# A change to a kernel

A Trainium2 kernel in raw Bass. Each change is traced through the code before it is run; then its result is given, and at the end why.

## The inputs

From the reference program:

~~~python
kernel_name = 'mk_seq_postln_d2_jaxref_r8_070d94'
~~~

The reference program's inputs, by name, type and shape:

~~~text
L0_attn_x: float32 [1, 2048, 128]
L0_attn_Wq: float32 [128, 1024]
L0_attn_Wk: float32 [128, 1024]
L0_attn_Wv: float32 [128, 1024]
L0_attn_Wo: float32 [1024, 128]
L0_attn_bo: float32 [128]
L0_ffn_W1: float32 [512, 128]
L0_ffn_b1: float32 [512]
L0_ffn_W2: float32 [128, 512]
L0_ffn_b2: float32 [128]
L1_attn_qkv_w: float32 [192, 128]
L1_attn_qkv_alpha: float32 [192, 1]
L1_attn_bias_q: float32 [1, 16, 1, 1]
L1_attn_bias_k: float32 [1, 16, 1, 1]
L1_attn_q_alpha: float32 [1, 16, 1, 1]
L1_attn_q_zp: float32 [1, 16, 1, 1]
L1_attn_k_alpha: float32 [1, 16, 1, 1]
L1_attn_k_zp: float32 [1, 16, 1, 1]
L1_attn_v_alpha: float32 [1, 16, 1, 1]
L1_attn_v_zp: float32 [1, 16, 1, 1]
L1_attn_attn_alpha: float32 [1, 16, 1, 1]
L1_attn_attn_zp: float32 [1, 16, 1, 1]
L1_attn_proj_w: float32 [128, 64]
L1_attn_proj_b: float32 [128]
L1_attn_proj_alpha: float32 [128, 1]
L1_ffn_Wg: float32 [128, 16]
L1_ffn_bg: float32 [16]
L1_ffn_W1: float32 [16, 128, 512]
L1_ffn_b1: float32 [16, 512]
L1_ffn_W2: float32 [16, 512, 128]
L1_ffn_b2: float32 [16, 128]
~~~

## The kernel

This version passes the check below. Parts that the changes do not touch are left out, as marked.

~~~python
from contextlib import ExitStack
import numpy as np
import concourse.bass as bass
from concourse import mybir
F32 = mybir.dt.float32
F16 = mybir.dt.float16
BF16 = mybir.dt.bfloat16
I32 = mybir.dt.int32
U32 = mybir.dt.uint32
ALU = mybir.AluOpType
ACT = mybir.ActivationFunctionType
AX = mybir.AxisListType.X
P = 128
S = 2048
D = 128
TILES = S // P
HEADS = 16
HD = 64
PAIRS = HEADS // 2
GROUPS = TILES // 4
RAW_MASK = -8e9
EXP_SCALE = 1.0 / 8.0
VW = 2 * HD + 1
VSTRIDE = VW + 1
ACC = HD + 2
BUFS = 3
# ... lines 27 to 33 stand in the diff
class Unit:
    def __init__(self, index, head, within, turn):
        self.index, self.head, self.turn = index, head, turn
        self.slot = head % 3
        self.group, key_pair = SHAPES[within]
        self.first = key_pair == 0
        self.last = key_pair == 2 * self.group + 1
        first = 2 * key_pair
        r = [max(0, j - 4 * self.group) for j in (first, first + 1)]
        second = 512 if r[0] == 0 else (4 - r[0]) * P
        self.keys = [(first, r[0], 0), (first + 1, r[1], second)]
        self.width = second + (4 - r[1]) * P
        self.rider = None
SHAPES = [(g, k) for g in range(GROUPS) for k in range(2 * g + 2)]
UNITS_OF_HEAD = len(SHAPES)
PAIR_UNITS = 2 * UNITS_OF_HEAD
def all_units():
    order = [(head, g) for g in range(GROUPS) for head in range(2)]
    order += [(head, g) for head in range(2, HEADS) for g in range(GROUPS)]
    units = []
    for turn, (head, g) in enumerate(order):
        units += [Unit(len(units) + k, head, g * (g + 1) + k, turn) for k in range(2 * g + 2)]
    return units
UNITS = all_units()
NU = len(UNITS)
LAST = {u.head: u.index for u in UNITS}
class Job:
    def __init__(self, kind, pair, group=0, blocks=()):
        self.kind, self.pair, self.group, self.blocks = kind, pair, group, blocks
        self.first = self.last = False
        self.ride = None
def max_jobs(pair, g):
    jobs = [Job("max", pair, g, [(r, c, 0, 512)]) for c in range(g) for r in range(4)]
    jobs.append(Job("max", pair, g, [(3, g, 0, 4 * P)]))
    jobs.append(Job("max", pair, g, [(0, g, 0, P), (2, g, P, 3 * P)]))
    jobs.append(Job("max", pair, g, [(1, g, 0, 2 * P)]))
    jobs[0].first = jobs[-1].last = True
    return jobs
def pair_jobs(pair):
# ... lines 73 to 80 stand in the diff
    v = [Job("v", 0, c) for c in range(2)]
# ... lines 82 to 133 stand in the diff
            return kept.enter_context(nc.sbuf_tensor(name, shape, dt))
        def sb(name, shape, dt=F32):
            return ctx.enter_context(nc.sbuf_tensor(name, shape, dt))
        self.psum = kept.enter_context(nc.psum_tensor("psum", [P, 8, 512], F32))
        self.heads_out = keep("heads_out", [P, TILES, HEADS * HD])
        self.ident = keep("ident", [P, P])
        self.ident16 = keep("ident16", [P, P], F16)
        self.wo = keep("wo", [P, PAIRS, D])
        self.ffn_w1 = keep("ffn_w1", [P, 4, D])
        self.ffn_w2 = keep("ffn_w2", [P, 4 * D])
        self.ffn_b1 = keep("ffn_b1", [P, 4])
        self.xt_hi = sb("xt_hi", [P, S], F16)
        self.xt_lo = sb("xt_lo", [P, S], F16)
        self.w_hi = sb("w_hi", [P, 3, HEADS * HD], F16)
        self.w_lo = sb("w_lo", [P, 3, HEADS * HD], F16)
        self.corner = sb("corner", [P, 2, P], BF16)
        self.identb, self.mask_ik = self.corner[:, 0, :], self.corner[:, 1, :]
        self.half = sb("half", [P, 2, 2, P], BF16)
        self.mask_ki = sb("mask_ki", [P, P], BF16)
        self.kq = sb("kq", [P, 4, S], F16)
        self.kq_hi, self.kq_lo = self.kq[:, 0:2, :], self.kq[:, 2:4, :]
        self.high = [sb(f"high{i}", [P, 2, S], F16) for i in range(3)]
        self.mixed = [sb(f"mixed{i}", [HD + 1, 2, S], F16) for i in range(3)]
        self.v = [sb(f"v{i}", [P, TILES, VSTRIDE], F16) for i in range(4)]
        self.part_max = sb("part_max", [P, 2, 2, 4, 4])
        self.neg_max = sb("neg_max", [P, 2, 2, 4], F16)
        self.shift = sb("shift", [8, GROUPS, P], F16)
        self.prob = [sb(f"prob{i}", [P, 1024])[:] for i in range(PROB_RING)]
        self.prob_hi = [sb(f"prob_hi{i}", [P, 1024], F16) for i in range(HI_RING)]
        self.prob_lo = [sb(f"prob_lo{i}", [P, 1024], F16) for i in range(LOW_RING)]
        self.inv_sum = sb("inv_sum", [P, 2, 4])
        self.x = [self.prob[b].rearrange("p (t d) -> p t d", d=D) for b in range(2)]
        self.buf = [self.psum[:, 2 * b:2 * b + 2, :].rearrange("p b n -> p (b n)") for b in range(BUFS)]
        self.acc = [self.psum[:, 6 + b, 0:4 * ACC].rearrange("p (t n) -> p t n", n=ACC) for b in range(2)]
def attention(nc, m, ins, early, sem):
    wraw = m.heads_out
    x_loaded = [sem(f"x_loaded{b}") for b in range(4)]
    first_w, rest_w = sem("first_w"), [sem(f"rest_w{t}") for t in range(3)]
    consts, halves, ones = sem("consts"), sem("halves"), sem("ones")
    x_turned, xt_high, xt_low = sem("x_turned"), sem("xt_high"), sem("xt_low")
    w_high, w_low = sem("w_high"), sem("w_low")
    full = [sem(f"buf_full{b}") for b in range(BUFS)]
    free = [sem(f"buf_free{b}") for b in range(BUFS)]
    high_done = sem("high_done")
    spread = [[sem(f"spread{i}{c}") for c in range(4)] for i in range(3)]
    neg_max_ready = sem("neg_max_ready")
    ride_full, ride_placed = sem("ride_full"), sem("ride_placed")
    low_dve, low_pool = sem("low_dve"), sem("low_pool")
# ... lines 182 to 185 left out
    def on_pool(u):
        return u.index < NU - END
    def lows(index):
        mine = [on_pool(u) for u in UNITS[:index + 1]]
        return sum(mine), len(mine) - sum(mine)
    def wait_low(engine, index):
        by_pool, by_dve = lows(index)
        if on_pool(UNITS[index]):
# ... lines 194 to 196 left out
    def spread_count(head):
        return (head // 3 + 1) * CHUNK
    with nc.Block() as block:
        @block.tensor
        def _(pe):
            def take(what):
                if what.turns > 0:
                    pe.wait_ge(free[what.buf], what.turns)
                if what.after is not None:
                    pe.wait_ge(ride_placed, what.after.ride + 1)
                return m.buf[what.buf]
            def turn_x(job):
                b = job.group
# ... lines 210 to 215 left out
            def kq(job):
                out = take(job)
                if job.pair == 0:
                    pe.wait_ge(xt_low, job.group + 1)
                    pe.wait_ge(w_low, 1)
                elif job.pair == 1:
                    pe.wait_ge(w_low, 4)
                c = slice(job.group * 512, (job.group + 1) * 512)
                w = slice(job.pair * P, (job.pair + 1) * P)
# ... lines 225 to 229 left out
                last.then_inc(full[job.buf], 1)
            def values(job):
                out = take(job)
                if job.pair == 0:
                    pe.wait_ge(xt_low, 2 * job.group + 2)
                    pe.wait_ge(w_low, 2)
                w = slice(job.pair * P, (job.pair + 1) * P)
                for t in range(8):
                    tok = slice((8 * job.group + t) * P, (8 * job.group + t + 1) * P)
# ... lines 239 to 242 left out
                last.then_inc(full[job.buf], 1)
            def maxima(job):
                out = take(job)
                g = job.group
                if job.first:
                    pe.wait_ge(high_done, KQ[job.pair, g].place + 1)
                if job.first and job.pair == 0 and g == 0:
                    pe.wait_ge(halves, 64)
                for n, (r, c, col, width) in enumerate(job.blocks):
                    q = slice((4 * g + r) * P, (4 * g + r + 1) * P)
                    k = slice(c * 512, c * 512 + width)
                    for side in range(2):
                        rows = slice(side * HD, (side + 1) * HD)
                        o = out[:, side * 512 + col:side * 512 + col + width]
                        last = pe.matmul(o, m.kq_hi[rows, 1, q], m.kq_hi[rows, 0, k], start=(n == 0), stop=(c < g),
                                         skip_group_check=True)
                    if c == g:
                        for h in range(2):
                            for side in range(2):
                                end = side * 512 + col + width
                                rows = slice(side * HD, (side + 1) * HD)
                                last = pe.matmul(out[:, end - P:end], m.half[rows, h, 0, :], m.half[rows, h, 1, :],
                                                 start=False, stop=(h == 1), skip_group_check=True)
                last.then_inc(full[job.buf], 1)
            def turn_shift(job):
                out = take(job)
                pe.wait_ge(neg_max_ready, 4 * job.pair + job.group + 1)
                pe.wait_ge(consts, 8)
                pe.matmul(out[0:8, 0:P], m.neg_max[:, job.group % 2, :, :].rearrange("p a r -> p (a r)"), m.ident16[:],
                          start=True, stop=True).then_inc(full[job.buf], 1)
            def run(job):
                if job.kind == "x":
                    turn_x(job)
                elif job.kind == "kq":
                    kq(job)
                elif job.kind == "v":
                    values(job)
                elif job.kind == "max":
                    maxima(job)
                else:
                    turn_shift(job)
            def scores(u):
                out = take(u)
                if u.first:
                    pe.wait_ge(spread[u.slot][u.group], spread_count(u.head))
                    if u.group == 0 and u.head < 3:
                        pe.wait_ge(ones, u.head + 1)
                k_hh, q_hl = m.high[u.slot][:, 0, :], m.high[u.slot][:, 1, :]
                q_hm, k_l1 = m.mixed[u.slot][:, 0, :], m.mixed[u.slot][:, 1, :]
                for j, r, col in u.keys:
                    n = (4 - r) * P
                    o = out[:, col:col + n]
                    keys = slice(j * P, (j + 1) * P)
                    queries = slice((4 * u.group + r) * P, (4 * u.group + 4) * P)
                    pe.matmul(o, k_hh[:, keys], q_hl[:, queries], start=True, stop=False)
                    if j >= 4 * u.group:
                        pe.matmul(o[:, 0:P], m.identb, m.mask_ki[:], start=False, stop=False)
                    last = pe.matmul(o, k_l1[:, keys], q_hm[:, queries], start=False, stop=True)
                last.then_inc(full[u.buf], 1)
                if u.rider is not None:
                    job = u.rider
                    pe.wait_ge(neg_max_ready, 4 * job.pair + job.group + 1)
                    pe.matmul(out[0:8, 512:512 + P], m.neg_max[:, job.group % 2, :, :].rearrange("p a r -> p (a r)"),
# ... lines 306 to 311 stand in the diff
                    pe.wait_ge(xt_low, 4)
                hi, lo = m.prob_hi[u.index % HI_RING], m.prob_lo[u.index % LOW_RING]
                acc, v = m.acc[u.turn % 2], m.v[u.head % 4]
                for j, first, col in u.keys:
                    for r in range(first, 4):
                        c = slice(col + (r - first) * P, col + (r - first + 1) * P)
                        end = j == 4 * u.group + r
                        pe.matmul(acc[:, r, 0:HD + 1], hi[:, c], v[:, j, HD:VW], start=(j == 0 and r == 0), stop=False,
                                  skip_group_check=True)
                        pe.matmul(acc[:, r, 0:HD], hi[:, c], v[:, j, 0:HD], start=False, stop=False,
                                  skip_group_check=True)
                        last = pe.matmul(acc[:, r, 0:HD + 1], lo[:, c], v[:, j, HD:VW], start=False, stop=end,
                                         skip_group_check=True)
                last.then_inc(weighed, 1)
            pe.wait_ge(consts, 4)
            for job in PLAN[-1]:
                run(job)
# ... lines 329 to 338 stand in the diff
        @block.scalar
        def _(act):
            def turn_high(job):
                b = job.group
                act.wait_ge(x_turned, b + 1)
                act.activation(m.xt_hi[:, b * 512:(b + 1) * 512], m.psum[:, 6 + b % 2, :], ACT.Copy).then_inc(xt_high, 1)
            def kq_high(job):
                c = slice(job.group * 512, (job.group + 1) * 512)
                if job.pair > 0:
                    for head in (2 * job.pair - 2, 2 * job.pair - 1):
                        act.wait_ge(spread[head % 3][job.group], spread_count(head))
                act.wait_ge(full[job.buf], job.turns + 1)
                act.activation(m.kq_hi[:, :, c], m.buf[job.buf].rearrange("p (b n) -> p b n", b=2), ACT.Copy)\
                    .then_inc(high_done, 1)
            def v_high(job):
                src = m.buf[job.buf].rearrange("p (t d) -> p t d", d=P)
                tiles = slice(8 * job.group, 8 * job.group + 8)
                act.wait_ge(full[job.buf], job.turns + 1)
                for side in range(2):
                    head = 2 * job.pair + side
                    if head > 3:
                        act.wait_ge(weighed, LAST[head - 4] + 1)
                    last = act.activation(m.v[head % 4][:, tiles, HD:2 * HD], src[:, :, side * HD:(side + 1) * HD], ACT.Copy)
                last.then_inc(high_done, 1)
            def high(jobs):
                for job in jobs:
                    if job.kind == "x":
                        turn_high(job)
                    elif job.kind == "kq":
                        kq_high(job)
                    elif job.kind == "v":
                        v_high(job)
            def exponents(u):
                i = u.index
                src = m.buf[u.buf][:, 0:u.width]
                act.wait_ge(full[u.buf], u.turns + 1)
                if i >= HI_RING:
                    act.wait_ge(weighed, i - HI_RING + 1)
                act.activation(m.prob_hi[i % HI_RING][:, 0:u.width], src, ACT.Exp, scale=EXP_SCALE)
                if i >= PROB_RING:
                    wait_low(act, i - PROB_RING)
                act.activation(m.prob[i % PROB_RING][:, 0:u.width], src, ACT.Exp, scale=EXP_SCALE)\
                    .then_inc(free[u.buf], 1)
            def rest_high(t):
                c = slice(P if t < 2 else 0, HEADS * HD)
                act.wait_ge(rest_w[t], 16)
                act.activation(m.w_hi[:, t, c], wraw[:, t, c], ACT.Copy).then_inc(w_high, 1)
            for t, n in enumerate(("L0_attn_Wk", "L0_attn_Wq")):
                act.dma_start(wraw[:, t, 0:P], ins[n][:, 0:P]).then_inc(first_w, 16)
            act.dma_start(wraw[:, 2, :], ins["L0_attn_Wv"]).then_inc(rest_w[2], 16)
            for t, n in enumerate(("L0_attn_Wk", "L0_attn_Wq")):
                act.dma_start(wraw[:, t, P:HEADS * HD], ins[n][:, P:HEADS * HD]).then_inc(rest_w[t], 16)
            act.wait_ge(first_w, 32)
            act.activation(m.w_hi[:, 0:2, 0:P], wraw[:, 0:2, 0:P], ACT.Copy).then_inc(w_high, 1)
            cut = PLAN[-1].index(KQ[0, 0])
            high(PLAN[-1][:cut])
            rest_high(2)
            high(PLAN[-1][cut:-1])
            rest_high(0)
            high(PLAN[-1][-1:])
# ... lines 399 to 406 stand in the diff
                b = job.group
                c = slice(b * 512, (b + 1) * 512)
                dve.wait_ge(xt_high, b + 1)
                dve.tensor_tensor(m.xt_lo[:, c], m.psum[:, 6 + b % 2, :], m.xt_hi[:, c], ALU.subtract).then_inc(xt_low, 1)
            def kq_low(job):
                c = slice(job.group * 512, (job.group + 1) * 512)
                dve.wait_ge(high_done, job.place + 1)
                dve.tensor_tensor(m.kq_lo[:, :, c], m.buf[job.buf].rearrange("p (b n) -> p b n", b=2), m.kq_hi[:, :, c],
                                  ALU.subtract).then_inc(free[job.buf], 1)
            def v_low(job):
                src = m.buf[job.buf].rearrange("p (t d) -> p t d", d=P)
                tiles = slice(8 * job.group, 8 * job.group + 8)
                dve.wait_ge(high_done, job.place + 1)
                for side in range(2):
                    v = m.v[(2 * job.pair + side) % 4]
                    last = dve.tensor_tensor(v[:, tiles, 0:HD], src[:, :, side * HD:(side + 1) * HD], v[:, tiles, HD:2 * HD],
                                             ALU.subtract)
                last.then_inc(free[job.buf], 1)
            def maxima(job):
                g = job.group
                src = m.buf[job.buf].rearrange("p (b n) -> p b n", b=2)
                dve.wait_ge(full[job.buf], job.turns + 1)
                for r, c, col, width in job.blocks:
                    last = dve.tensor_reduce(m.part_max[:, g % 2, :, r, c:c + 1], src[:, :, col:col + width], AX, ALU.max)
                last.then_inc(free[job.buf], 1)
                if job.last:
                    dve.wait_ge(free[job.buf], job.turns + 1)
                    dve.tensor_reduce(m.neg_max[:, g % 2, :, :], m.part_max[:, g % 2, :, :, 0:g + 1], AX, ALU.max,
                                      negate=True).then_inc(neg_max_ready, 1)
            def place_shift(job):
                if job.pair > 0:
                    for head in (2 * job.pair - 2, 2 * job.pair - 1):
                        dve.wait_ge(spread[head % 3][job.group], spread_count(head))
                if job.ride is None:
                    dve.wait_ge(full[job.buf], job.turns + 1)
                    dve.tensor_copy(m.shift[:, job.group, :], m.buf[job.buf][0:8, 0:P]).then_inc(free[job.buf], 1)
# ... lines 443 to 452 stand in the diff
                        kq_low(job)
                    elif job.kind == "v":
                        v_low(job)
                    elif job.kind == "max":
                        maxima(job)
                    else:
                        place_shift(job)
            def low(u):
                i = u.index
                dve.wait_ge(free[u.buf], u.turns + 1)
                if i >= LOW_RING:
                    dve.wait_ge(weighed, i - LOW_RING + 1)
                c = slice(0, u.width)
                dve.tensor_tensor(m.prob_lo[i % LOW_RING][:, c], m.prob[i % PROB_RING][:, c], m.prob_hi[i % HI_RING][:, c],
                                  ALU.subtract).then_inc(low_dve, 1)
            def invert(u):
                dve.wait_ge(weighed, u.index + 1)
                dve.reciprocal(m.inv_sum[:, u.turn % 2, :], m.acc[u.turn % 2][:, :, HD]).then_inc(inv_ready, 1)
            def normalise(u):
                out = m.heads_out[:, 4 * u.group:4 * u.group + 4, u.head * HD:(u.head + 1) * HD]
                dve.wait_ge(inv_ready, u.turn + 1)
                dve.tensor_tensor(out, m.acc[u.turn % 2][:, :, 0:HD],
# ... lines 475 to 493 stand in the diff
            normalise(UNITS[NU - 1])
        @block.gpsimd
        def _(pool):
            pool.memset(m.ident[:], 0.0).then_inc(consts, 1)
            pool.memset(m.corner[:, 1, :], 0.0).then_inc(consts, 1)
            pool.memset(m.mask_ki[:], 0.0).then_inc(consts, 1)
            pool.wait_ge(consts, 3)
            pool.affine_select(out=m.ident[:], in_=m.ident[:], compare_op=ALU.not_equal, fill=1.0,
                               base=0, pattern=[[-1, P]], channel_multiplier=1).then_inc(consts, 1)
            pool.affine_select(out=m.corner[:, 1, :], in_=m.corner[:, 1, :], compare_op=ALU.is_ge, fill=RAW_MASK,
                               base=0, pattern=[[-1, P]], channel_multiplier=1).then_inc(consts, 1)
            pool.affine_select(out=m.mask_ki[:], in_=m.mask_ki[:], compare_op=ALU.is_ge, fill=RAW_MASK,
                               base=0, pattern=[[1, P]], channel_multiplier=-1).then_inc(consts, 1)
            pool.wait_ge(consts, 4)
            pool.tensor_scalar(m.identb, m.ident[:], 1.0, None, ALU.mult).then_inc(consts, 1)
            pool.tensor_scalar(m.ident16[:], m.ident[:], 1.0, None, ALU.mult).then_inc(consts, 1)
            def low_weights(count, t, c):
                pool.wait_ge(w_high, count)
                pool.tensor_tensor(m.w_lo[:, t, c], wraw[:, t, c], m.w_hi[:, t, c], ALU.subtract).then_inc(w_low, 1)
            low_weights(1, slice(0, 2), slice(0, P))
            for v in m.v:
                pool.memset(v[:, :, 2 * HD:VW], 1.0).then_inc(consts, 1)
            pool.wait_ge(w_low, 1)
            pool.wait_ge(consts, 12)
            pool.wait_ge(ones, 1)
            for n in (1, 2):
                pool.memset(m.mixed[n][HD:HD + 1, 1, :], 1.0).then_inc(ones, 1)
                pool.wait_ge(ones, n + 1)
            low_weights(2, 2, slice(0, HEADS * HD))
            low_weights(3, 0, slice(P, HEADS * HD))
            low_weights(4, 1, slice(P, HEADS * HD))
            for u in UNITS:
                if not on_pool(u):
                    continue
                i = u.index
                pool.wait_ge(free[u.buf], u.turns + 1)
                if i >= LOW_RING:
                    pool.wait_ge(weighed, i - LOW_RING + 1)
                c = slice(0, u.width)
                pool.tensor_tensor(m.prob_lo[i % LOW_RING][:, c], m.prob[i % PROB_RING][:, c], m.prob_hi[i % HI_RING][:, c],
                                   ALU.subtract).then_inc(low_pool, 1)
        @block.sync
        def _(sp):
            def send_kq(head, c):
                i, side = head % 3, head % 2
                at, rows, done = slice(c * 512, (c + 1) * 512), slice(side * HD, (side + 1) * HD), spread[head % 3][c]
                sp.dma_start(m.high[i][0:HD, :, at], m.kq[rows, 0:2, at]).then_inc(done, 16)
                sp.dma_start(m.high[i][HD:P, :, at], m.kq[rows, 0:4:3, at]).then_inc(done, 16)
                sp.dma_start(m.mixed[i][0:HD, :, at], m.kq[rows, 1:3, at]).then_inc(done, 16)
            def send_shift(head, g):
                i, side = head % 3, head % 2
                sp.dma_start(m.mixed[i][HD:HD + 1, 0, g * 512:(g + 1) * 512].rearrange("a (r n) -> a r n", n=P),
                             m.shift[4 * side:4 * side + 4, g, :]).then_inc(spread[i][g], 16)
            def scored(head):
                u = UNITS[LAST[head]]
                sp.wait_ge(full[u.buf], u.turns + 1)
            def send(head, job):
                if job.ride is None:
                    sp.wait_ge(free[job.buf], job.turns + 1)
                else:
                    sp.wait_ge(ride_placed, job.ride + 1)
                if head > 2:
                    scored(head - 3)
                if job.kind == "kq":
                    send_kq(head, job.group)
                else:
                    send_shift(head, job.group)
            for b in range(4):
                src = ins["L0_attn_x"][:, 512 * b:512 * b + 512, :].rearrange("a (t p) d -> p (a t) d", p=P)
                sp.dma_start(m.x[b // 2][:, 4 * (b % 2):4 * (b % 2) + 4, :], src).then_inc(x_loaded[b], 16)
            sp.wait_ge(consts, 7)
            for side in range(2):
# ... lines 566 to 572 stand in the diff
                    sp.dma_start(m.ffn_w1[:], ins["L0_ffn_W1"].rearrange("(a p) n -> p a n", p=P)).then_inc(early, 16)
# ... lines 574 to 586 stand in the diff
FT = FF // P
Q1 = 64
H1 = 4
SCALE1 = H1 ** -0.5
EXPERTS = 16
CAP = S // EXPERTS
ROW = D + 1
YE = 4
SLOTS = 8
G = 512
PARAMS = ["L1_attn_bias_q", "L1_attn_bias_k", "L1_attn_q_alpha", "L1_attn_k_alpha", "L1_attn_v_alpha",
          "L1_attn_q_zp", "L1_attn_k_zp", "L1_attn_v_zp", "L1_attn_attn_alpha", "L1_attn_attn_zp"]
BQ, BK, QA, KA, VA, QZ, KZ, VZ, AA, AZ = range(10)
class Chain:
    def __init__(self, engine, sem, base=0):
        self.engine, self.sem, self.base, self.count = engine, sem, base, 0
    def mark(self, instruction):
        instruction.then_inc(self.sem, 1)
        self.count += 1
    def wait(self):
        self.engine.wait_ge(self.sem, self.base + self.count)
    def step(self, instruction):
        self.mark(instruction)
        self.wait()
def moments(dve, c, stats, mv):
    c.mark(dve.tensor_tensor(mv[:, :, 0:2], stats[:, :, 1:3], stats[:, :, 4:6], ALU.add))
    c.step(dve.tensor_tensor(mv[:, :, 2:3], stats[:, :, 1:2], stats[:, :, 4:5], ALU.subtract))
    c.step(dve.scalar_tensor_tensor(mv[:, :, 3:4], mv[:, :, 2:3], 0.25, mv[:, :, 2:3], ALU.mult, ALU.mult))
    c.mark(dve.tensor_scalar(mv[:, :, 0:1], mv[:, :, 0:1], 0.5, None, ALU.mult))
    c.step(dve.scalar_tensor_tensor(mv[:, :, 1:2], mv[:, :, 1:2], 1.0 / D, mv[:, :, 3:4], ALU.mult, ALU.add))
class Tail:
    def __init__(self, nc, m, ctx):
        def sb(name, shape, dt=F32):
            return ctx.enter_context(nc.sbuf_tensor(name, shape, dt))
        self.nc = nc
        self.ew1 = sb("ew1", [P, SLOTS, FF])
        self.ew2 = sb("ew2", [P, SLOTS, FT, D])
        self.eb2 = sb("eb2", [P, EXPERTS, D])
        self.x2 = sb("x2", [P, TILES, D])
        self.stats = sb("e_stats", [P, TILES, 6])
        self.mv = sb("e_mv", [P, TILES, 4])
        self.var = sb("e_var", [P, TILES])
        self.dev = sb("e_dev", [P, TILES])
        self.rstd = sb("e_rstd", [P, TILES])
        self.shift = sb("e_shift", [P, TILES])
        self.wg = sb("e_wg", [P, EXPERTS])
        self.x2t = sb("x2t", [P, 2, S], F16)
# ... lines 634 to 641 left out
        self.free = m.heads_out[:].rearrange("p t n -> p (t n)")
        self.x3t = self.free[:, 3 * S:4 * S]
        self.x3 = self.free[:, 5 * S:5 * S + TILES * ROW].rearrange("p (a n) -> p a n", n=ROW)
# ... lines 645 to 658 left out
def layer0_rest(nc, m, t, ins, early, sem):
# ... lines 660 to 710 left out
    def pair(name):
        return [sem(f"{name}0"), sem(f"{name}1")]
    dev_asked, dev_done = pair("dev_asked"), pair("dev_done")
    x_ready = pair("x_ready")
    x_hi_done, x_lo_done, x1b_done = pair("x_hi_done"), pair("x_lo_done"), sem("x1b_done")
    x_turned, xt_done = pair("x_turned"), pair("xt_done")
# ... lines 717 to 720 left out
    LAST = GROUPS - 1
# ... lines 722 to 726 left out
    with nc.Block() as block:
        @block.sync
        def _(sp):
            with nc.allow_non_contiguous_dma("small parameters, once"):
# ... lines 731 to 742 left out
                loads += [(t.row[:, i, :], ins[n].rearrange("a h b c -> (a b c) h")) for i, n in enumerate(PARAMS)]
# ... lines 744 to 750 left out
        def _(pe):
# ... lines 752 to 776 left out
            def turn_x(g, n):
# ... lines 778 to 783 left out
                elif n == 1:
                    pe.wait_ge(xt_done[0], 2)
                for a, x in enumerate((x_hi[n], x_lo[n])):
# ... lines 787 to 871 left out
            range_product(LAST)
        @block.scalar
        def _(act):
# ... lines 875 to 939 left out
        def _(dve):
# ... lines 941 to 1011 left out
            extremes(LAST)
# ... lines 1013 to 1017 left out
        def _(pool):
# ... lines 1019 to 1021 left out
            def step(i):
                nonlocal count
# ... lines 1024 to 1026 left out
            for k, (w, q) in enumerate(((m.ffn_w1[:].rearrange("p a n -> p (a n)"), w1q), (m.ffn_w2[:], w2q))):
# ... lines 1028 to 1056 left out
class Front:
# ... lines 1058 to 1067 left out
    def scale(self, dve, c):
# ... lines 1069 to 1071 left out
        dve.scalar_tensor_tensor(t.shift[:], t.mv[:, :, 0], -1.0, t.rstd[:], ALU.mult, ALU.mult)\
            .then_inc(self.scale_ready, 1)
    def on_act(self, act):
# ... lines 1075 to 1078 left out
        for g in range(GROUPS + 1):
            if g < GROUPS:
                for k in range(4 * g, 4 * g + 4):
                    last = act.activation(t.x3[:, k, 0:D], t.x2[:, k, :], ACT.Identity, scale=t.rstd[:, k:k + 1],
                                          bias=t.shift[:, k:k + 1])
# ... lines 1084 to 1100 left out
def attention1_check(nc, m, t, sem):
# ... lines 1102 to 1107 left out
    empty = t.free[:, 0:TILES * ROW].rearrange("p (a n) -> p a n", n=ROW)
    zero_done, filled = sem("c_zero"), sem("c_filled")
    t.rows_in = nc.dram_tensor("expert_rows", (S, ROW), F32, kind="Internal").ap()
    t.rows_out = nc.dram_tensor("expert_out", (S, D), F32, kind="Internal").ap()
    full, chain, asked, expd = (sem("c_full"), sem("c_chain"), sem("c_asked"), sem("c_exp"))
    with nc.Block() as block:
        @block.tensor
        def _(pe):
# ... lines 1116 to 1120 left out
        def _(dve):
# ... lines 1122 to 1159 left out
        def _(pool):
# ... lines 1161 to 1166 left out
        def _(sp):
# ... lines 1168 to 1172 left out
        def _(act):
# ... lines 1174 to 1176 left out
def attention1_general(nc, m, t, sem):
    sb = t.sb
    qt = t.free[0:Q1, 0:3 * S].rearrange("p (a n) -> p a n", n=S)
# ... lines 1180 to 1191 left out
    e = t.free[:, 3 * S:4 * S]
    at = t.free[:, 4 * S:5 * S]
# ... lines 1194 to 1205 left out
    with nc.Block() as block:
        @block.gpsimd
        def _(pool):
            taken = pool.value_load(t.bad[0:1, 0:1], min_val=0, max_val=1)
            with pool.If(taken):
                pool.memset(seln[:], 1.0).then_inc(pool_done, 1)
                pool.wait_ge(pool_done, 1)
                pool.affine_select(out=sel[:], in_=seln[:], compare_op=ALU.is_ge, fill=0.0, base=0,
                                   pattern=[[-H1, HEADS]], channel_multiplier=1).then_inc(pool_done, 1)
                pool.wait_ge(pool_done, 2)
                pool.affine_select(out=sel[:], in_=sel[:], compare_op=ALU.is_ge, fill=0.0, base=H1 - 1,
                                   pattern=[[H1, HEADS]], channel_multiplier=-1).then_inc(pool_done, 1)
        @block.tensor
        def _(pe):
            taken = pe.value_load(t.bad[0:1, 0:1], min_val=0, max_val=1)
            with pe.If(taken):
# ... lines 1222 to 1245 left out
                with pe.Fori(0, HEADS) as h:
                    with pe.Fori(0, TILES) as i:
# ... lines 1248 to 1258 left out
                        for k in range(TILES):
                            last = pe.matmul(m.psum[:, 0, 0:H1], at[:, k * P:(k + 1) * P],
# ... lines 1261 to 1270 left out
        def _(act):
# ... lines 1272 to 1279 left out
        def _(dve):
            taken = dve.value_load(t.bad[0:1, 0:1], min_val=0, max_val=1)
            with dve.If(taken):
# ... lines 1283 to 1325 left out
                with dve.Fori(0, HEADS) as h:
                    with dve.Fori(0, TILES) as i:
# ... lines 1328 to 1342 left out
                        c.step(dve.tensor_copy(at[:], flat(4)))
# ... lines 1344 to 1363 left out
def experts(nc, m, t, ins, out, sem):
    sb = t.sb
    r = sb("e_r", [P, TILES, D])
    x3, stats, mv, var, dev, rstd, shift = t.x3, t.stats, t.mv, t.var, t.dev, t.rstd, t.shift
# ... lines 1368 to 1370 left out
    top = sb("e_top", [P, TILES, 8])
# ... lines 1372 to 1389 left out
    back = t.free[:, S:2 * S].rearrange("p (a n) -> p a n", n=D)
# ... lines 1391 to 1412 left out
    with nc.Block() as block:
        @block.sync
        def _(sp):
# ... lines 1416 to 1434 left out
        def _(pool):
# ... lines 1436 to 1439 left out
            pool.affine_select(out=tri[:], in_=onesb[:], compare_op=ALU.is_ge, fill=0.0, base=0,
# ... lines 1441 to 1452 left out
        def _(act):
# ... lines 1454 to 1470 left out
            for g in range(GROUPS):
# ... lines 1472 to 1474 left out
                for k in range(4 * g, 4 * g + 4):
                    last = act.activation(r[:, k, :], r[:, k, :], ACT.Identity, scale=rstd[:, k:k + 1],
                                          bias=shift[:, k:k + 1])
                last.then_inc(out_ready, 1)
        @block.tensor
        def _(pe):
            def count(g):
# ... lines 1482 to 1484 left out
                for k in range(4 * g + 3):
                    first = max(0, k + 1 - 4 * g)
                    last = pe.matmul(out[:, first * EXPERTS:], onesb[:],
                                     hot[:, k:k + 1, :].broadcast_to([P, 4 - first, EXPERTS]),
# ... lines 1489 to 1528 left out
        def _(dve):
            c = Chain(dve, chain)
            def choose(g):
# ... lines 1532 to 1534 left out
                for k in range(4 * g, 4 * g + 4):
                    c.mark(dve.max(top[:, k, :], logit[:, k, :]))
                c.wait()
                for k in range(4 * g, 4 * g + 4):
                    c.mark(dve.max_index(topi[:, k, :], top[:, k, :], logit[:, k, :]))
                dve.tensor_tensor(lm[:, s, :], logit[:, s, :], top[:, s, 0:1].broadcast_to([P, 4, EXPERTS]),
# ... lines 1541 to 1546 left out
            def place(g):
                s = tiles(g)
                dve.wait_ge(counted, g + 1)
                dve.wait_ge(hot_ready, g + 1)
                c.step(dve.tensor_tensor(cnt[:, s, :], count_bank[g % 2].rearrange("p (a n) -> p a n", n=EXPERTS), hot[:, s, :], ALU.mult))
                c.step(dve.tensor_reduce(pos[:, s], cnt[:, s, :], AX, ALU.add))
                c.mark(dve.tensor_scalar(keep[:, s], pos[:, s], float(CAP), None, ALU.is_le))
                c.step(dve.tensor_scalar(slot[:, s], idx[:, s], float(CAP), 2.0 * S - 1.0, ALU.mult, ALU.add))
                c.step(dve.tensor_tensor(slot[:, s], slot[:, s], pos[:, s], ALU.add))
                c.step(dve.scalar_tensor_tensor(slot[:, s], keep[:, s], -2.0 * S, slot[:, s], ALU.mult, ALU.add))
                dve.tensor_copy(slotu[:, s], slot[:, s]).then_inc(slots_ready, 1)
            dve.wait_ge(consts, 3)
            choose(0)
            for g in range(GROUPS):
                if g + 1 < GROUPS:
                    choose(g + 1)
                place(g)
# ... lines 1564 to 1583 left out
            def finish(g):
                dve.wait_ge(last_dev, g + 1)
                c.step(dve.reciprocal(rstd[:, tiles(g)], dev[:, tiles(g)]))
                dve.scalar_tensor_tensor(shift[:, tiles(g)], mv[:, tiles(g), 0], -1.0, rstd[:, tiles(g)], ALU.mult,
# ... lines 1588 to 1597 left out
def build(nc, ins, out):
    with ExitStack() as kept:
        def sem(name):
            return kept.enter_context(nc.semaphore(name))
        with ExitStack() as ctx:
            m = Memory(nc, kept, ctx)
            early = sem("early")
            attention(nc, m, ins, early, sem)
        t = Tail(nc, m, kept)
# ... lines 1607 to 1612 left out
def kernel(**inputs):
# ... lines 1614 to 1617 left out
    for name in INPUTS:
        a = np.ascontiguousarray(inputs[name])
        arrays[f"in_{name}"] = a
        ins[name] = nc.dram_tensor(f"in_{name}", a.shape, mybir.dt.from_np(a.dtype), kind="ExternalInput").ap()
    out = nc.dram_tensor("out_x", (1, S, D), F32, kind="ExternalOutput").ap()
# ... lines 1623 to 1625 left out
~~~

## The check

Each version is built for the chip and then run in the instruction-level simulator with its race detector on. The run must end, and the outputs must be finite and agree with the reference within bounds. A version can fail by a data race, a semaphore race, a deadlock, NaN or inf, wrong values, a read of memory that it has not written, or a refusal by the build. The simulator fills memory that was never written with NaN and refuses most reads of bytes that still belong to an earlier tile.

## Change 1, to the kernel above

~~~diff
--- before.py
+++ after.py
@@ -27,7 +27,7 @@
 HI_RING = 4
 LOW_RING = 3
 PROB_RING = 3
-CAUGHT_UP = 17
+FIRST = (14, 28)
 BEYOND = 3
 END = 34
 KQ_DMAS = 3
@@ -73,8 +73,13 @@
     kq = [Job("kq", pair, c) for c in range(4)]
     v = [Job("v", pair, c) for c in range(2)]
     top = [max_jobs(pair, g) for g in range(GROUPS)]
-    return (kq[0:1] + top[0][:-1] + kq[1:2] + top[0][-1:] + top[1][:-2] + kq[2:3] + top[1][-2:] + top[2][:-2]
-            + kq[3:4] + top[2][-2:] + v + top[3])
+    return (kq[0:2] + top[0] + top[1][:-4] + kq[2:3] + top[1][-4:] + top[2][:-4]
+            + kq[3:4] + top[2][-4:] + v + top[3])
+def spread_jobs(plan, jobs, begin, end):
+    at = [begin + k * (end - begin) // len(jobs) for k in range(len(jobs))]
+    for h, job in zip(at, jobs):
+        plan[h].append(job)
+    return at
 def first_jobs(plan):
     x = [Job("x", 0, b) for b in range(4)]
     kq = [Job("kq", 0, c) for c in range(4)]
@@ -82,52 +87,71 @@
     top = [max_jobs(0, g) for g in range(GROUPS)]
     shift = [Job("shift", 0, g) for g in range(GROUPS)]
     plan[-1] = x[0:2] + kq[0:1] + top[0] + x[2:4] + shift[0:1] + kq[1:2]
-    plan[0] = top[1][0:4] + kq[2:3]
-    plan[1] = v[0:1] + top[1][4:7]
-    plan[2] = top[2][0:2] + shift[1:2] + top[2][2:3]
-    rest = top[2][3:7] + kq[3:4] + top[2][7:] + top[3][0:1] + shift[2:3] + top[3][1:2]
-    for k, job in enumerate(rest):
-        plan[3 + k * 6 // len(rest)].append(job)
-    plan[9] = v[1:2] + top[3][2:3]
-    for k, job in enumerate(top[3][3:]):
-        plan[10 + k * 6 // len(top[3][3:])].append(job)
-    plan[16] = shift[3:4]
+    spread_jobs(plan, top[1][0:3] + kq[2:3] + top[1][3:5] + v[0:1] + top[1][5:7], 0, 4)
+    plan[4] = top[2][0:1] + shift[1:2] + top[2][1:3]
+    spread_jobs(plan, top[2][3:5] + kq[3:4] + top[2][5:] + top[3][0:1] + shift[2:3] + top[3][1:2], 5, FIRST[0])
+    spread_jobs(plan, v[1:2] + top[3][2:] , FIRST[0], FIRST[1])
+    plan[FIRST[1] + 1] += shift[3:4]
+    return FIRST[1]
 def job_plan():
-    plan = {i: [] for i in range(-1, NU)}
-    first_jobs(plan)
-    begin = CAUGHT_UP
+    plan = {h: [] for h in range(-1, 2 * NU)}
+    begin = first_jobs(plan)
     for pair in range(1, PAIRS):
         jobs = pair_jobs(pair)
-        end = pair * PAIR_UNITS + BEYOND
-        for k, job in enumerate(jobs):
-            at = begin + k * (end - begin) // len(jobs)
-            plan[at].append(job)
+        end = 2 * (pair * PAIR_UNITS + BEYOND)
+        for at, job in zip(spread_jobs(plan, jobs, begin, end), jobs):
             if job.kind == "max" and job.last:
-                carrier = next(u for u in UNITS[at + 3:] if u.last and u.rider is None)
+                carrier = next(u for u in UNITS[at // 2 + 3:] if u.last and u.rider is None)
                 assert carrier.index < pair * PAIR_UNITS + job.group * (job.group + 1) - 1
                 carrier.rider = Job("shift", pair, job.group)
         begin = end
     return plan
 PLAN = job_plan()
 def place_all():
-    order = [job for job in PLAN[-1] if job.kind != "x"] + UNITS[0:2]
-    for i in range(NU):
-        order += PLAN[i]
+    free, made = [0] * BUFS, [0] * BUFS
+    holder = [None] * BUFS
+    clock = {"pe": 0, "act": 0, "dve": 0}
+    riders = halved = 0
+    keys = {}
+    def place(what, fill, reader, drain):
+        nonlocal riders
+        b = min(range(BUFS), key=lambda b: (max(free[b], clock["pe"]), free[b]))
+        what.buf, what.turns = b, made[b]
+        what.after = holder[b].rider if isinstance(holder[b], Unit) else None
+        made[b] += 1
+        holder[b] = what
+        clock["pe"] = max(clock["pe"], free[b]) + fill
+        clock[reader] = max(clock[reader], clock["pe"] + 500) + drain
+        free[b] = clock[reader]
+        if isinstance(what, Unit) and what.rider is not None:
+            what.rider.ride, what.rider.buf = riders, b
+            riders += 1
+    def run(jobs):
+        nonlocal halved
+        for job in jobs:
+            if job.kind == "max":
+                width = sum(width for _, _, _, width in job.blocks)
+                place(job, width + 500, "dve", 5 * width + 200)
+            elif job.kind == "shift":
+                place(job, 200, "dve", 500)
+            elif job.kind in ("kq", "v"):
+                place(job, 3072, "act", 2400)
+                free[job.buf] = clock["dve"] = max(clock["dve"], clock["act"]) + 2800
+                job.place = halved
+                halved += 1
+                keys[job.kind, job.pair, job.group] = job
+    run(PLAN[-1])
+    for i in range(-2, NU):
+        if i >= 0:
+            run(PLAN[2 * i])
         if i + 2 < NU:
-            order.append(UNITS[i + 2])
-    riders = 0
-    for n, what in enumerate(order):
-        what.buf, what.turns = n % BUFS, n // BUFS
-        before = order[n - BUFS] if n >= BUFS else None
-        what.after = before.rider if isinstance(before, Unit) else None
-        if isinstance(what, Unit) and what.rider is not None:
-            what.rider.ride, what.rider.buf = riders, what.buf
-            riders += 1
-    halved = [what for what in order if isinstance(what, Job) and what.kind in ("kq", "v")]
-    for n, job in enumerate(halved):
-        job.place = n
-    return {(job.pair, job.group): job for job in halved if job.kind == "kq"}
-KQ = place_all()
+            place(UNITS[i + 2], 2 * UNITS[i + 2].width, "act", 4 * UNITS[i + 2].width + 400)
+        if i >= 0:
+            run(PLAN[2 * i + 1])
+        if i > 0:
+            clock["pe"] += UNITS[i - 1].width * 5 // 3
+    return tuple({(pair, group): job for (kind, pair, group), job in keys.items() if kind == name} for name in ("kq", "v"))
+KQ, VALUES = place_all()
 class Memory:
     def __init__(self, nc, kept, ctx):
         def keep(name, shape, dt=F32):
@@ -306,6 +330,9 @@
                               m.ident16[:], start=True, stop=True).then_inc(ride_full, 1)
             def weigh(u):
                 wait_low(pe, u.index)
+                if u.first and u.group % 2 == 0:
+                    job = VALUES[u.head // 2, u.group // 2]
+                    pe.wait_ge(free[job.buf], job.turns + 1)
                 if u.first and u.turn > 1:
                     pe.wait_ge(acc_free, u.turn - 1)
                 elif u.first:
@@ -329,10 +356,12 @@
             scores(UNITS[0])
             scores(UNITS[1])
             for i in range(NU):
-                for job in PLAN[i]:
+                for job in PLAN[2 * i]:
                     run(job)
                 if i + 2 < NU:
                     scores(UNITS[i + 2])
+                for job in PLAN[2 * i + 1]:
+                    run(job)
                 if i > 0:
                     weigh(UNITS[i - 1])
             weigh(UNITS[NU - 1])
@@ -399,8 +428,10 @@
             rest_high(1)
             for i in range(NU):
                 exponents(UNITS[i])
+                if i > 1:
+                    high(PLAN[2 * i - 3])
                 if i > 0:
-                    high(PLAN[i - 1])
+                    high(PLAN[2 * i - 2])
         @block.vector
         def _(dve):
             def turn_low(job):
@@ -443,10 +474,8 @@
                 else:
                     dve.wait_ge(ride_full, job.ride + 1)
                     dve.tensor_copy(m.shift[:, job.group, :], m.buf[job.buf][0:8, 512:512 + P]).then_inc(ride_placed, 1)
-            def run(jobs, kinds):
+            def run(jobs):
                 for job in jobs:
-                    if job.kind not in kinds:
-                        continue
                     if job.kind == "x":
                         turn_low(job)
                     elif job.kind == "kq":
@@ -475,19 +504,16 @@
                                   m.inv_sum[:, u.turn % 2, :].unsqueeze(2).broadcast_to([P, 4, HD]), ALU.mult)\
                     .then_inc(acc_free, 1)
             dve.memset(m.mixed[0][HD:HD + 1, 1, :], 1.0).then_inc(ones, 1)
-            run(PLAN[-1], ("x", "kq", "v", "max", "shift"))
+            run(PLAN[-1])
             for i in range(NU):
                 if not on_pool(UNITS[i]):
                     low(UNITS[i])
                 if i > 1 and UNITS[i - 2].last:
                     invert(UNITS[i - 2])
-                if i < CAUGHT_UP:
-                    run(PLAN[i], ("kq", "v", "max", "shift"))
-                else:
-                    run(PLAN[i - 1] if i > CAUGHT_UP else [], ("kq", "v"))
-                    run(PLAN[i], ("max", "shift"))
+                run(PLAN[2 * i])
                 if i + 2 < NU and UNITS[i + 2].rider is not None:
                     place_shift(UNITS[i + 2].rider)
+                run(PLAN[2 * i + 1])
                 if i > 1 and UNITS[i - 2].last:
                     normalise(UNITS[i - 2])
             invert(UNITS[NU - 1])
@@ -566,7 +592,7 @@
                 for h in range(2):
                     sp.dma_start(m.half[side * HD:(side + 1) * HD, h, :, :], m.corner[h * HD:(h + 1) * HD, :, :])\
                         .then_inc(halves, 16)
-            kept = [[], []]
+            kept = {}
             for i in range(-1, NU):
                 if i == PAIR_UNITS:
                     sp.dma_start(m.wo[:], ins["L0_attn_Wo"].rearrange("(a p) n -> p a n", p=P)).then_inc(early, 16)
@@ -574,13 +600,20 @@
                     sp.dma_start(m.ffn_w2[:], ins["L0_ffn_W2"]).then_inc(early, 16)
                     with nc.allow_non_contiguous_dma("one small vector, once"):
                         sp.dma_start(m.ffn_b1[:], ins["L0_ffn_b1"].rearrange("(a p) -> p a", p=P)).then_inc(early, 16)
-                made = [job for job in PLAN[i] if job.kind in ("kq", "shift")]
+                made = [job for job in (PLAN[2 * i] if i >= 0 else PLAN[-1]) if job.kind in ("kq", "shift")]
                 if 0 <= i < NU - 2 and UNITS[i + 2].rider is not None:
                     made.append(UNITS[i + 2].rider)
-                for side in range(2):
-                    kept[side] += [(2 * job.pair + side, job) for job in made]
-                    while kept[side] and (kept[side][0][0] < 3 or i >= LAST[kept[side][0][0] - 3] - 1):
-                        send(*kept[side].pop(0))
+                if i >= 0:
+                    made += [job for job in PLAN[2 * i + 1] if job.kind in ("kq", "shift")]
+                for job in made:
+                    for head in (2 * job.pair, 2 * job.pair + 1):
+                        jobs = kept.setdefault(head, [])
+                        jobs.append(job)
+                        while jobs and (head < 3 or i >= LAST[head - 3] - 1):
+                            send(head, jobs.pop(0))
+                for head, jobs in kept.items():
+                    while jobs and (head < 3 or i >= LAST[head - 3] - 1):
+                        send(head, jobs.pop(0))
 ROUND = 12582912.0
 EPS = 1e-5
 FF = 512
~~~

### Trace

1. Hunks in order.
 - `CAUGHT_UP` goes and `FIRST = (14, 28)` comes.
 - `pair_jobs`, `first_jobs` and `job_plan` reorder jobs onto half steps, keyed -1 to 2*NU-1, and choose rider carriers.
 - `place_all` picks a PSUM buffer by a modelled clock instead of `n % BUFS`, setting `buf`, `turns`, `after`, `ride`, `place`; it also returns `VALUES`.
 - `weigh` gains a wait on `free[job.buf]` for the values job.
 - PE runs `PLAN[2i]`, `scores(i+2)`, `PLAN[2i+1]`, `weigh(i-1)`.
 - ACT runs `exponents(i)`, `PLAN[2i-3]`, `PLAN[2i-2]`.
 - DVE runs all kinds in plan order, with the rider between the halves.
 - SP keeps one backlog per head.

2. Constants: `UNITS_OF_HEAD` = 2+4+6+8 = 20, `PAIR_UNITS` = 40, NU = 320. The last pair ends at half step 2*(280+3) = 566, below 640, so every `plan[h]` exists. No operand or SBUF tensor is added.

3. Does ACT meet its jobs in the order PE makes them? PE has scores(i), `PLAN[2(i-2)+1]`, weigh(i-3), `PLAN[2(i-1)]`, scores(i+1). ACT has exponents(i), `PLAN[2i-3]`, `PLAN[2i-2]`, exponents(i+1). These agree. At i=1 ACT takes `PLAN[0]`, at i=2 `PLAN[1]` and `PLAN[2]`. Nothing is skipped or repeated, and `job.place` follows the same order, so `high_done` counts fit.

4. Does `place_all` walk PE's order? It runs `PLAN[-1]`, places units 0 and 1 at i=-2,-1, then `PLAN[2i]`, unit i+2, `PLAN[2i+1]`. This matches, so `turns` per buffer counts the fills. Every fill waits `free[buf] >= turns`, and each fill yields one free increment, by ACT for a unit and by DVE for a job. Increments from two engines on one semaphore are therefore chained through PE; no wait is met by a stray one.

5. Could free buffer choice put a fill behind its own successor? Worst case: `PLAN[2i+1]` takes the buffer of scores(i+2). exponents(i+2) needs `weighed` of unit i-2 (PE step i-1) and the low of unit i-1. On DVE that low is at the start of step i-1; on Pool it needs the weighing of unit i-4. All were issued earlier. A kq in `PLAN[2i+1]` is drained after exponents(i+2), whose scores PE has issued. No cycle.

6. Riders: the carrier is a `u.last` unit with r = 2,3, width 256+128 = 384, so ACT reads only the first bank, while the rider writes columns 512 to 639 in the second. The next holder waits `ride_placed` through `after`, which `place` takes from the true holder. If `PLAN[2i+1]` takes that buffer, DVE places the rider before that half. That closes the bank conflict question.

7. First plan by hand. Nine jobs over 0..4 land at k*4//9: kq2 (k=3) in `PLAN[1]`, v0 (k=6) in `PLAN[2]`, last of top[1] (k=8) in `PLAN[3]`. `PLAN[4]` has shift1, before scores(4) at step 2. Its `neg_max_ready` 2 comes from DVE step 1. The next twelve go from 5: kq3 at 6, last of top[2] at 11, shift2 at 12, with scores(12) at step 10. Then fourteen go over 14..27, and shift3 is in `PLAN[29]`; scores(24) is at step 22. In `PLAN[29]` shift3 precedes pair 1's kq1.

8. Does PE read V before it is written? weigh(0) is at step 1 after `PLAN[2]` and waits for v0's free. v0's high follows exponents(2), and scores(2) was issued at step 0, so this cannot hang. Group 1 reads tiles 0 to 7, covered by v0. Group 2 of head 0 begins at unit 12, weighed at step 13; v1 is in `PLAN[14]`, step 7. The ones columns precede `w_low` 2, for which `values` waits after Pool's `consts` 12.

9. Pair 1: begin 28, end 86, 42 jobs. Last maxima k = 4,12,24,41 fall at 33,44,61,84; carriers are 23,31,39,45. The assertion bounds are 39,41,45,51, all met. Pair 2: 86 to 166 gives 93,108,131,164 with carriers 51,59,71,85 against 79,81,85,91. Later pairs repeat this shifted by 40 units.

10. Is `neg_max[g % 2]` overwritten before PE reads it? Pair 1's g0 is placed at DVE step 21, and g2's maximum comes at step 30; g1 is placed at 29, g3's maximum at 42. Pair 2's g0 maximum at 46 follows g2's placement at 37, and its g1 maximum at 54 follows g3's at 43. Placement waits for PE's rider matmul, so the order is explicit.

11. `kq` reuse: pair 1's kq0 at 28 follows the last pair 0 maxima at 27 in PE order, and ACT waits its `full`. `kq_high` also waits `spread` of both earlier heads. Head 3's sends are released at `LAST[0]-1` = 30, while pair 2's kq0 is at step 43. Each later odd head is released similarly early. The first max of group 1 in pair 1 (k=5, half 34) follows kq1 (29); group 2 has k=13 against 8, group 3 k=27 against 20.

12. V reuse: pair 2's v falls at halves 133 and 135, ACT near step 67, waiting on `LAST[0]` = 31 and `LAST[1]` = 39; heads 4 and 5 start at unit 80. Closed both ways.

13. SP: within a step it takes `PLAN[2i]`, the rider, `PLAN[2i+1]`, as DVE does. A kq of `PLAN[2i+1]` needs exponents(i+2); scores(i+2) needs only sends of earlier places. A backlog released at `LAST[h-3]-1` is for head h, while scores(i+2) then opens head h-2 (for the interleaved heads, something earlier), so neither waits for the other. Slot reuse passes `scored(head - 3)`, which follows PE's own spread wait. The dict's lists, not its keys, change in the last loop.

14. Weighing: the riskiest new access is PE's read of V now that round-robin turns no longer imply its readiness, and the added `pe.wait_ge(free[job.buf], job.turns + 1)` covers it. Buffer reuse is covered by `take`, and shift reuse by `spread`. Bodies left out are unaffected by the printed hunks. No fault was reached; the forecast is a pass, the residual risk being an ordering cycle in a late pair.

Verdict before the run: it passes the check (chance of passing: 86 in 100).

### Result

The version passed the check. It also gave the right result on a Trainium2 chip.

## Why change 1 passed

A near version failed with a data race:

~~~text
RaceCondition: Single-core race (core 0)
READ(v0) without proper synchronization with prior op WRITE(v0) which is DVE instruction #20, but this READ is only synchronized with DVE instructions through #19.
Prior Instruction I-12967 : DVE TensorTensor wait:S[high_done]>=4 out=[dt.float16@v0_set:[[2080, 128], [130, 8], [1, 64]]] in=[dt.float32@psum_set:[[4096, 128], [128, 8], [1, 64]], dt.float16@v0_set+64:[[2080, 128], [130, 8], [1, 64]]] op=AluOpType.subtract 
[cut]
~~~

From that version to this one:

~~~diff
--- before.py
+++ after.py
@@ -151,6 +151,6 @@
         if i > 0:
             clock["pe"] += UNITS[i - 1].width * 5 // 3
-    return {(pair, group): job for (kind, pair, group), job in keys.items() if kind == "kq"}
-KQ = place_all()
+    return tuple({(pair, group): job for (kind, pair, group), job in keys.items() if kind == name} for name in ("kq", "v"))
+KQ, VALUES = place_all()
 class Memory:
     def __init__(self, nc, kept, ctx):
@@ -331,4 +331,7 @@
             def weigh(u):
                 wait_low(pe, u.index)
+                if u.first and u.group % 2 == 0:
+                    job = VALUES[u.head // 2, u.group // 2]
+                    pe.wait_ge(free[job.buf], job.turns + 1)
                 if u.first and u.turn > 1:
                     pe.wait_ge(acc_free, u.turn - 1)
~~~

The place most easily broken is PE's read of V in `weigh`. `v_low` writes the low half of V on DVE after ACT's high half, and only its last instruction raises `free[job.buf]`. In the earlier kernel the third fill after `v[0:1]` took its buffer again under `n % BUFS` and waited for that increment. That fill was the last job of `plan[1]`, ahead of `weigh(UNITS[0])`.

`place_all` now picks the buffer modelled as usable soonest, so a later fill need not return to V's buffer before the weighing. `wait_low` and `acc_free` concern other data.

The near version had this placement without the V wait. Its prior write is DVE's subtraction into `v0` under `S[high_done]>=4`. That is the first values job: kq0, kq1, kq2 and v0 have places 0 to 3. The message does not print the reader; it is likely a matmul of the first `weigh`, covered only through DVE #19.

The added `pe.wait_ge(free[job.buf], job.turns + 1)`, using the `VALUES` map, restores the edge for groups 0 and 2. Groups 1 and 3 come later on PE and need the same two jobs. The rule comes from the message: a read must be synchronised with the prior write.

The trace in hindsight. The forecast was right. Steps 8 and 14 decided it, and by the real cause: the lost round-robin guarantee and the added wait. The half steps, carriers and assertion bounds in steps 7 and 9 recount correctly. Step 12 is false in "heads 4 and 5 start at unit 80": head 4 starts at unit 80, head 5 at unit 100. The conclusion stands, since both V halves are made well before. The simulator pass settles step 14's doubt about an ordering cycle in a late pair, and step 6's bank question for the simulator. The separate chip run gave the right result.

To carry over. When fixed buffer rotation is replaced by a computed choice, list the data whose readiness was implied only by a later refill waiting on the old buffer, and check that each reader is now covered by a wait on that producer, its own or an earlier one on its engine.
